# Rotating carrier slots for the DVE wait memsets and spread-out ACT scratch columns in a fused attention and LoRA block with hand-written semaphores

A Trainium2 kernel in raw Bass, reviewed for correctness before it was run.

## The reference

~~~python
import numpy as np
import jax
import jax.numpy as jnp
def _softmax(x, axis=-1):
    return jax.nn.softmax(x, axis=axis)
def _gelu(x):
    return jax.nn.gelu(x, approximate=True)
def _silu(x):
    return jax.nn.silu(x)
def _sigmoid(x):
    return jax.nn.sigmoid(x)
def _layernorm(x, axis=-1, eps=1e-05):
    m = jnp.mean(x, axis=axis, keepdims=True)
    v = jnp.var(x, axis=axis, keepdims=True)
    return (x - m) / jnp.sqrt(v + eps)
def _scatter_add(tgt, idx, src, axis=0):
    return tgt.at[idx].add(src)
def _segment_sum(src, seg, n):
    return jax.ops.segment_sum(src, seg, n)
kernel_name = 'mk_seq_preln_d1_jaxref_r8_961147'
def setup_inputs(seed: int=0):
    np.random.seed(seed)
    _w = jnp.asarray
    def _L0_attn_setup():
        import jax, jax.numpy as jnp
        import numpy as np
        import math
        B, S, DM = (1, 256, 512)
        H, HKV, HD = (32, 8, 128)
        EPS = 1e-06
        NEG_INF = -1e+30
        def _alibi_slopes(n_heads: int) -> np.ndarray:
            start = 2 ** (-2 ** (-(math.log2(n_heads) - 3)))
            return np.array([start * start ** i for i in range(n_heads)], dtype=np.float32)
        def _rmsnorm(t, w):
            tf = t.astype(jnp.float32)
            inv = jax.lax.rsqrt(jnp.mean(tf * tf, axis=-1, keepdims=True) + EPS)
            return (tf * inv * w).astype(t.dtype)
        key = jax.random.key(seed)
        ks = jax.random.split(key, 5)
        std = 0.02
        return {'x': jax.random.normal(ks[0], (B, S, DM), dtype=jnp.float32), 'Wq': jax.random.normal(ks[1], (H * HD, DM), dtype=jnp.float32) * std, 'Wk': jax.random.normal(ks[2], (HKV * HD, DM), dtype=jnp.float32) * std, 'Wv': jax.random.normal(ks[3], (HKV * HD, DM), dtype=jnp.float32) * std, 'Wo': jax.random.normal(ks[4], (H * HD, DM), dtype=jnp.float32).T * (std / math.sqrt(2 * 32)), 'q_norm_w': jnp.ones((HD,), dtype=jnp.float32), 'k_norm_w': jnp.ones((HD,), dtype=jnp.float32)}
    _L0_attn_in = _L0_attn_setup()
    def _L0_ffn_setup():
        import jax, jax.numpy as jnp
        import numpy as np
        ALPHA = 32
        R = 16
        SCALING = ALPHA / R
        key = jax.random.key(seed)
        k1, k2, k3, k4 = jax.random.split(key, 4)
        B_, S, D = (4, 256, 512)
        H, r, O = (8, R, 512)
        x = jax.random.normal(k1, (B_, S, D), dtype=jnp.float32)
        A = jax.random.normal(k2, (H, r, D), dtype=jnp.float32) * 0.02
        Bm = jax.random.normal(k3, (H, O, r), dtype=jnp.float32) * 0.02
        Wr = jax.random.normal(k4, (H, D), dtype=jnp.float32) * 0.02
        br = jnp.zeros((H,), dtype=jnp.float32)
        return {'x': x, 'A': A, 'B': Bm, 'Wr': Wr, 'br': br}
    _L0_ffn_in = _L0_ffn_setup()
    _d = {'L0_attn_x': _L0_attn_in['x'], 'L0_attn_Wq': _L0_attn_in['Wq'], 'L0_attn_Wk': _L0_attn_in['Wk'], 'L0_attn_Wv': _L0_attn_in['Wv'], 'L0_attn_Wo': _L0_attn_in['Wo'], 'L0_attn_q_norm_w': _L0_attn_in['q_norm_w'], 'L0_attn_k_norm_w': _L0_attn_in['k_norm_w'], 'L0_ffn_A': _L0_ffn_in['A'], 'L0_ffn_B': _L0_ffn_in['B'], 'L0_ffn_Wr': _L0_ffn_in['Wr'], 'L0_ffn_br': _L0_ffn_in['br']}
    _x0 = _d['L0_attn_x']
    _d['L0_attn_x'] = jax.random.normal(jax.random.fold_in(jax.random.key(seed), 1), (2, 1024, 512), dtype=_x0.dtype)
    del _x0
    return _d
def reference(L0_attn_x, L0_attn_Wq, L0_attn_Wk, L0_attn_Wv, L0_attn_Wo, L0_attn_q_norm_w, L0_attn_k_norm_w, L0_ffn_A, L0_ffn_B, L0_ffn_Wr, L0_ffn_br):
    def _L0_attn_ref(x, Wq, Wk, Wv, Wo, q_norm_w, k_norm_w):
        import jax, jax.numpy as jnp
        import numpy as np
        import math
        B, S, DM = (1, 256, 512)
        H, HKV, HD = (32, 8, 128)
        EPS = 1e-06
        NEG_INF = -1e+30
        def _alibi_slopes(n_heads: int) -> np.ndarray:
            start = 2 ** (-2 ** (-(math.log2(n_heads) - 3)))
            return np.array([start * start ** i for i in range(n_heads)], dtype=np.float32)
        def _rmsnorm(t, w):
            tf = t.astype(jnp.float32)
            inv = jax.lax.rsqrt(jnp.mean(tf * tf, axis=-1, keepdims=True) + EPS)
            return (tf * inv * w).astype(t.dtype)
        b, s, _ = x.shape
        G = H // HKV
        q = (x @ Wq.T).reshape(b, s, H, HD).transpose(0, 2, 1, 3)
        k = (x @ Wk.T).reshape(b, s, HKV, HD).transpose(0, 2, 1, 3)
        v = (x @ Wv.T).reshape(b, s, HKV, HD).transpose(0, 2, 1, 3)
        q = _rmsnorm(q, q_norm_w)
        k = _rmsnorm(k, k_norm_w)
        qg = q.reshape(b, HKV, G, s, HD)
        scores = jnp.einsum('bkgqd,bksd->bkgqs', qg, k) / math.sqrt(HD)
        slopes = jnp.asarray(_alibi_slopes(H)).reshape(HKV, G)
        pos = jnp.arange(s, dtype=jnp.float32)
        rel = pos[None, :] - pos[:, None]
        bias = jnp.where(rel > 0, NEG_INF, slopes[:, :, None, None] * rel)
        attn = jax.nn.softmax(scores + bias[None], axis=-1)
        out = jnp.einsum('bkgqs,bksd->bkgqd', attn, v)
        out = out.reshape(b, H, s, HD).transpose(0, 2, 1, 3).reshape(b, s, H * HD)
        return out @ Wo.T
    def _L0_ffn_ref(x, A, B, Wr, br):
        import jax, jax.numpy as jnp
        import numpy as np
        ALPHA = 32
        R = 16
        SCALING = ALPHA / R
        H = A.shape[0]
        router_logits = jnp.einsum('bsd,hd->bsh', x, Wr) + br
        scores = H * jax.nn.softmax(router_logits, axis=-1)
        low = jnp.einsum('bsd,hrd->bshr', x, A)
        out = jnp.einsum('bshr,hor,bsh->bso', low, B, scores)
        return SCALING * out
    x = L0_attn_x
    x = x + _L0_attn_ref(_layernorm(x, axis=-1), L0_attn_Wq, L0_attn_Wk, L0_attn_Wv, L0_attn_Wo, L0_attn_q_norm_w, L0_attn_k_norm_w)
    x = x + _L0_ffn_ref(_layernorm(x, axis=-1), L0_ffn_A, L0_ffn_B, L0_ffn_Wr, L0_ffn_br)
    return x
_drawn_inputs = setup_inputs
def setup_inputs(seed=0):
    import zlib
    import numpy as np
    out = dict(_drawn_inputs(seed))
    spreads = {'L0_attn_q_norm_w': (1.0, 0.6), 'L0_attn_k_norm_w': (1.0, 0.6), 'L0_ffn_br': (0.0, 0.1)}
    factors = {'L0_attn_Wq': 3.269, 'L0_attn_Wk': 3.268}
    for name, (base, spread) in spreads.items():
        noise = np.random.default_rng([zlib.crc32(name.encode()), seed]).standard_normal(out[name].shape)
        drawn = base * np.exp(spread * noise) if base else spread * noise
        out[name] = jnp.asarray(drawn.astype(out[name].dtype))
    for name, factor in factors.items():
        out[name] = (out[name] * factor).astype(out[name].dtype)
    return out
~~~

## The kernel before

This version failed with a data race:

~~~text
RaceCondition: Single-core race (core 0)
WRITE(scratch) without proper synchronization with prior op WRITE(scratch) which is DVE instruction #44, but this WRITE is only synchronized with DVE instructions through #41.
Prior Instruction I-1042 : DVE Memset wait:S[ln_stats]>=R[DVE_tmp_1039] out=[dt.float32@scratch_set:[[1, 128], [1, 1]]] mode=Const constant=0 
Current Instruction I-1047 : DVE Memset wait:S[ln_stats]>=R[DVE_tmp_1044] out=[dt.float32@scratch_set:[[1, 128], [1, 1]]] mode=Const constant=0 
~~~

~~~python
import math
from contextlib import ExitStack
import numpy as np
import concourse.bass as bass
from concourse import mybir
ALU = mybir.AluOpType
ACT = mybir.ActivationFunctionType
F32 = mybir.dt.float32
F32R = mybir.dt.float32r
P = 128
LN_EPS = 1e-5
RMS_EPS = 1e-6
NEG_INF = -1e30
LORA_SCALING = 32 / 16
BIG = 3e38
def alibi_slopes(n_heads):
    start = 2 ** (-2 ** (-(math.log2(n_heads) - 3)))
    return np.array([start * start ** i for i in range(n_heads)], dtype=np.float32)
def attention_lora_block(nc, x, Wq, Wk, Wv, Wo, q_norm_w, k_norm_w, A, B, Wr, br, out):
    NB, S, DM = x.shape
    HD = q_norm_w.shape[0]
    H = Wq.shape[0] // HD
    NG = Wk.shape[0] // HD
    G = H // NG
    NE, RK, _ = A.shape
    NT = S // P
    C = DM // P
    W512 = G * HD
    assert HD == P and W512 == 512 and DM == 512 and NE * RK == P and S == 1024
    slopes = alibi_slopes(H)
    RING = 3
    LAG = RING - 1
    PIECES = NT * (NT + 1) // 2
    COUNTS = {
        "turned": (3, NT, 2 * C + C // 2 + 2 + NT + PIECES, 2 * NT),
        "hi_done": (0, NT, 2 * C + C // 2 + 2 + NT + PIECES, 0),
        "lo_done": (3, NT, 2 * C + C // 2 + 2 + NT + PIECES, 2 * NT),
        "ln_stats": (0, NT, 0, NT), "ln_moments": (0, NT, 0, NT), "ln_var_eps": (0, 2, 0, 2),
        "ln_rstd": (0, 2, 0, 2), "xn_ready": (0, NT, 0, NT),
        "bias_ready": (0, 0, G, 0),
        "kv_full": (0, 0, NT // 2, 0), "kv_hi": (0, 0, NT // 2, 0), "kv_lo": (0, 0, NT // 2, 0),
        "k_sum_eps": (0, 0, 1, 0), "k_inv": (0, 0, 1, 0), "k_normed": (0, 0, 2, 0),
        "q_full": (0, 0, NT, 0), "q_squares": (0, 0, NT, 0), "q_sum_eps": (0, 0, NT, 0),
        "q_inv": (0, 0, NT, 0), "q_normed": (0, 0, NT, 0),
        "s_full": (0, 0, NT * G, 0), "s_max": (0, 0, NT * G, 0), "p_exp": (0, 0, NT * G, 0),
        "p_inv": (0, 0, 2 * NT, 0), "p_ready": (0, 0, NT * G, 0),
        "o_full": (0, 0, NT, 0), "o_hi": (0, 0, NT, 0), "o_lo": (0, 0, NT, 0),
        "y_full": (0, 0, NT, 0), "y_added": (0, 0, NT, 0),
        "f_full": (0, 0, 0, NT), "f_max": (0, 0, 0, NT), "f_exp": (0, 0, 0, NT), "f_inv": (0, 0, 0, NT),
        "f_gate": (0, 0, 0, NT), "f_low": (0, 0, 0, NT), "f_out": (0, 0, 0, NT), "f_added": (0, 0, 0, NT),
    }
    def ln_at(name, b):
        pro, ln, grp, ffn = COUNTS[name]
        return b * (ln + NG * grp + ffn) + pro
    def group_at(name, b, g):
        pro, ln, grp, ffn = COUNTS[name]
        return b * (ln + NG * grp + ffn) + g * grp + (pro + ln)
    def ffn_at(name, b):
        pro, ln, grp, ffn = COUNTS[name]
        return b * (ln + NG * grp + ffn) + (pro + ln + NG * grp)
    with ExitStack() as ctx:
        def sb(name, shape, dt=F32):
            return ctx.enter_context(nc.sbuf_tensor(name, shape, dt))
        def psum(name, shape):
            return ctx.enter_context(nc.psum_tensor(name, shape, F32))
        def sem(name):
            return ctx.enter_context(nc.semaphore(name))
        xnT_hi = sb("xnT_hi", [P, C, S], F32R)
        xnT_lo = sb("xnT_lo", [P, C, S], F32R)
        y = sb("y", [P, NT, DM])
        wqT_hi = sb("wqT_hi", [P, C, W512], F32R)
        wqT_lo = sb("wqT_lo", [P, C, W512], F32R)
        wkvT_hi = sb("wkvT_hi", [P, C, 2 * HD], F32R)
        wkvT_lo = sb("wkvT_lo", [P, C, 2 * HD], F32R)
        woT_hi = sb("woT_hi", [P, G, DM], F32R)
        woT_lo = sb("woT_lo", [P, G, DM], F32R)
        wq_raw = sb("wq_raw", [P, G, DM])
        wkv_raw = sb("wkv_raw", [P, 2, DM])
        wo_raw = sb("wo_raw", [P, C, W512])
        kT_hi = sb("kT_hi", [P, S], F32R)
        kT_lo = sb("kT_lo", [P, S], F32R)
        v_hi = sb("v_hi", [P, NT, HD], F32R)
        v_lo = sb("v_lo", [P, NT, HD], F32R)
        rel = sb("rel", [P, S])
        bias = sb("bias", [P, G, S])
        probs = sb("probs", [P, 2, G, S])
        qn = sb("qn", [P, G, HD])
        qT_hi = sb("qT_hi", [P, 2, G, P], F32R)
        qT_lo = sb("qT_lo", [P, 2, G, P], F32R)
        pT_hi = sb("pT_hi", [P, RING, G * P], F32R)
        pT_lo = sb("pT_lo", [P, RING, G * P], F32R)
        oT_hi = sb("oT_hi", [P, G, P], F32R)
        oT_lo = sb("oT_lo", [P, G, P], F32R)
        arT = sb("arT", [P, C, P + NE])
        bT = sb("bT", [P, DM])
        ident = sb("ident", [P, P])
        slope_row = sb("slope_row", [P, H])
        minus_half = sb("minus_half", [P, NT])
        ln_eps = sb("ln_eps", [P, NT // 2])
        rms_eps = sb("rms_eps", [P, NT])
        scratch = sb("scratch", [P, 1])
        wq_norm = sb("wq_norm", [P, 1])
        wk_norm = sb("wk_norm", [P, 1])
        wk_scaled = sb("wk_scaled", [P, 1])
        br_row = sb("br_row", [P, NE])
        stats = sb("stats", [P, NT, 6])
        moments = sb("moments", [P, NT, 2])
        var_eps = sb("var_eps", [P, NT])
        rstd = sb("rstd", [P, NT])
        k_sum = sb("k_sum", [P, NT])
        k_sum_eps_t = sb("k_sum_eps_t", [P, NT])
        k_inv_t = sb("k_inv_t", [P, NT])
        q_sum = sb("q_sum", [P, G])
        q_sum_eps_t = sb("q_sum_eps_t", [P, G])
        q_inv_t = sb("q_inv_t", [P, G])
        neg_max = sb("neg_max", [P, 2, G])
        p_sum = sb("p_sum", [P, 2, G])
        p_inv_t = sb("p_inv_t", [P, 2, G])
        f_neg_max = sb("f_neg_max", [P, NT])
        f_sum = sb("f_sum", [P, NT])
        f_inv_t = sb("f_inv_t", [P, NT])
        slots = probs[:].rearrange("p a h s -> p (a h) s")
        k_raw = slots[:, 0, :].rearrange("p (t d) -> p t d", d=HD)
        k_norm = slots[:, 1, :].rearrange("p (t d) -> p t d", d=HD)
        x_normed = slots[:, :, 0:DM]
        x_turned = slots[:, :, DM:2 * DM]
        low_gated = bias[:, 0, :].rearrange("p (t n) -> p t n", n=P)
        low_turned = bias[:, 1, :].rearrange("p (t n) -> p t n", n=P)
        a_raw = slots[:, 0, 0:DM]
        wr_raw = slots[0:NE, 1, 0:DM]
        b_raw = slots[:, 2, 0:DM].rearrange("p (o h r) -> p o h r", o=C, r=RK)
        f_logits, f_weights, f_gates = (
            bias[:, 2, i * NT * NE:(i + 1) * NT * NE].rearrange("p (t n) -> p t n", n=NE) for i in range(3))
        s_ps = psum("s_ps", [P, 1024])
        turn_ps = [psum(f"turn_ps{i}", [P, 512]) for i in range(RING)]
        q_ps = psum("q_ps", [P, 512])
        o_ps = psum("o_ps", [P, 512])
        y_ps = psum("y_ps", [P, 512])
        sems = {name: sem(name) for name in COUNTS}
        ident_ready = sem("ident_ready")
        rel_ready = sem("rel_ready")
        tables_ready = sem("tables_ready")
        wk_scaled_ready = sem("wk_scaled_ready")
        pool_step = sem("pool_step")
        small_loaded = sem("small_loaded")
        ffn_loaded = sem("ffn_loaded")
        x_loaded = [sem(f"x_loaded{i}") for i in range(NT // 2)]
        wkv_loaded = sem("wkv_loaded")
        wq_loaded = sem("wq_loaded")
        wo_loaded = sem("wo_loaded")
        stored = sem("stored")
        WKV0, WQ0, WO0, K0, Q0 = 0, C // 2, C // 2 + C, C // 2 + 2 * C, C // 2 + 2 * C + 2
        order = {("q", 0): Q0}
        n = Q0 + 1
        for s in range(NT + 1):
            if s:
                half = (s + 1) // 2
                for j in range(half):
                    order[("p", s - 1, j)] = n
                    n += 1
            if s < NT - 1:
                order[("q", s + 1)] = n
                n += 1
            if s:
                for j in range(half, s):
                    order[("p", s - 1, j)] = n
                    n += 1
        assert n == COUNTS["turned"][2]
        UNIT_X, UNIT_LOW, n = {}, {}, 0
        for i in range(NT + 3):
            if i < NT:
                UNIT_X[i], n = n, n + 1
            if 0 <= i - 3 < NT:
                UNIT_LOW[i - 3], n = n, n + 1
        def piece(s, j):
            return s * (s + 1) // 2 + j
        block = ctx.enter_context(nc.Block())
        @block.sync
        def _(sp):
            x_v = x.rearrange("b (t p) d -> b p t d", p=P)
            out_v = out.rearrange("b (t p) d -> b p t d", p=P)
            wq_v = Wq.rearrange("(g h p) d -> g p h d", h=G, p=P)
            wk_v = Wk.rearrange("(g p) d -> g p d", p=P)
            wv_v = Wv.rearrange("(g p) d -> g p d", p=P)
            wo_v = Wo.rearrange("(c p) (g n) -> g p c n", p=P, n=W512)
            def load_weights(g):
                sp.dma_start(wkv_raw[:, 0, :], wk_v[g]).then_inc(wkv_loaded, 16)
                sp.dma_start(wkv_raw[:, 1, :], wv_v[g]).then_inc(wkv_loaded, 16)
                sp.dma_start(wq_raw[:], wq_v[g]).then_inc(wq_loaded, 16)
                sp.dma_start(wo_raw[:], wo_v[g]).then_inc(wo_loaded, 16)
            def load_x(b):
                for i in range(NT // 2):
                    sp.dma_start(y[:, 2 * i:2 * i + 2, :], x_v[b, :, 2 * i:2 * i + 2, :]).then_inc(x_loaded[i], 16)
            def store(b):
                for t in range(NT):
                    sp.wait_ge(sems["f_added"], ffn_at("f_added", b) + t + 1)
                    sp.dma_start(out_v[b, :, t, :], y[:, t, :]).then_inc(stored, 16)
            load_x(0)
            load_weights(0)
            for b in range(NB):
                with sp.Fori(0, NG - 1) as g:
                    sp.wait_ge(sems["turned"], group_at("turned", b, g) + K0)
                    load_weights(g + 1)
                if b < NB - 1:
                    sp.wait_ge(sems["turned"], group_at("turned", b, NG - 1) + K0)
                    load_weights(0)
                store(b)
                sp.wait_ge(stored, 16 * NT * (b + 1))
                if b < NB - 1:
                    load_x(b + 1)
        @block.scalar
        def _(act):
            act.dma_start(a_raw, A.rearrange("h r d -> (h r) d")).then_inc(ffn_loaded, 16)
            act.dma_start(wr_raw, Wr).then_inc(ffn_loaded, 16)
            for o in range(C):
                act.dma_start(b_raw[:, o], B.rearrange("h (o p) r -> o p h r", p=P)[o]).then_inc(ffn_loaded, 16)
            act.dma_start(wq_norm[:], q_norm_w.rearrange("(p a) -> p a", a=1)).then_inc(small_loaded, 16)
            act.dma_start(wk_norm[:], k_norm_w.rearrange("(p a) -> p a", a=1)).then_inc(small_loaded, 16)
            act.dma_start(br_row[:], br.rearrange("(a n) -> a n", a=1).broadcast_to((P, NE))).then_inc(small_loaded, 16)
            act.wait_ge(small_loaded, 48)
            act.wait_ge(wk_scaled_ready, 1)
            def high(base, unit, target, source, scale=None):
                act.wait_ge(sems["turned"], base + unit + 1)
                if scale is None:
                    nc.scalar.activation(target, source, ACT.Copy).then_inc(sems["hi_done"], 1)
                else:
                    nc.scalar.activation(target, source, ACT.Copy, scale=scale).then_inc(sems["hi_done"], 1)
            with act.Fori(0, NB) as b:
                base = ln_at("turned", b)
                for t in range(NT):
                    high(base, t, xnT_hi[:, :, t * P:(t + 1) * P],
                         turn_ps[t % RING][:].rearrange("p (c n) -> p c n", c=C))
                with act.Fori(0, NG) as g:
                    def at(name):
                        return group_at(name, b, g)
                    base = at("turned")
                    def bank(unit):
                        return turn_ps[unit % RING][:]
                    def exp(s, h):
                        n = s * G + h
                        L = (s + 1) * P
                        act.wait_ge(sems["s_max"], at("s_max") + n + 1)
                        row = probs[:, s % 2, h, 0:L]
                        nc.scalar.activation(row, row, ACT.Exp, bias=neg_max[:, s % 2, h:h + 1], scale=-1.0,
                                             accum_out=p_sum[:, s % 2, h:h + 1]).then_inc(sems["p_exp"], 1)
                    def q_square(s):
                        act.wait_ge(sems["q_full"], at("q_full") + s + 1)
                        for h in range(G):
                            last = nc.scalar.activation(qn[:, h, :], q_ps[:, h * HD:(h + 1) * HD], ACT.Square,
                                                        accum_out=q_sum[:, h:h + 1])
                        last.then_inc(sems["q_squares"], 1)
                    def q_high(s):
                        unit = order[("q", s)]
                        high(base, unit, qT_hi[:, s % 2].rearrange("p h n -> p (h n)"), bank(unit), wq_norm[:])
                    def p_high(s, blocks):
                        for j in blocks:
                            unit = order[("p", s, j)]
                            high(base, unit, pT_hi[:, piece(s, j) % RING, :], bank(unit))
                    def o_high(s):
                        act.wait_ge(sems["o_full"], at("o_full") + s + 1)
                        nc.scalar.activation(oT_hi[:].rearrange("p h n -> p (h n)"), o_ps[:], ACT.Copy).then_inc(sems["o_hi"], 1)
                    for i in range(C // 2):
                        high(base, WKV0 + i, wkvT_hi[:, 2 * i:2 * i + 2, :].rearrange("p c n -> p (c n)"), bank(WKV0 + i))
                    for c in range(C):
                        high(base, WQ0 + c, wqT_hi[:, c, :], bank(WQ0 + c))
                    for i in range(NT // 2):
                        ps = (q_ps, o_ps)[i % 2][:].rearrange("p (t n) -> p t n", t=2)
                        act.wait_ge(sems["kv_full"], at("kv_full") + i + 1)
                        for t in range(2):
                            nc.scalar.activation(qn[:, t, :], ps[:, t, 0:HD], ACT.Square,
                                                 accum_out=k_sum[:, 2 * i + t:2 * i + t + 1])
                        nc.scalar.activation(v_hi[:, 2 * i:2 * i + 2, :], ps[:, :, HD:2 * HD], ACT.Copy).then_inc(sems["kv_hi"], 1)
                    for h in range(G):
                        high(base, WO0 + h, woT_hi[:, h, :], bank(WO0 + h))
                    q_square(0)
                    for i in range(2):
                        high(base, K0 + i, kT_hi[:, i * 512:(i + 1) * 512], bank(K0 + i), wk_scaled[:])
                    q_high(0)
                    for s in range(NT + 1):
                        half = (s + 1) // 2
                        if s < NT:
                            exp(s, 0)
                            exp(s, 1)
                        if s < NT - 1:
                            q_square(s + 1)
                        if s < NT:
                            exp(s, 2)
                        if s:
                            p_high(s - 1, range(half))
                        if s < NT - 1:
                            q_high(s + 1)
                        if s < NT:
                            exp(s, 3)
                        if s:
                            p_high(s - 1, range(half, s))
                            o_high(s - 1)
                for t in range(NT):
                    act.wait_ge(sems["f_max"], ffn_at("f_max", b) + t + 1)
                    nc.scalar.activation(f_weights[:, t, :], f_logits[:, t, :], ACT.Exp, bias=f_neg_max[:, t:t + 1],
                                         scale=-1.0, accum_out=f_sum[:, t:t + 1]).then_inc(sems["f_exp"], 1)
        @block.gpsimd
        def _(pool):
            nc.gpsimd.memset(ident[:], 0.0).then_inc(pool_step, 1)
            nc.gpsimd.iota(rel[:], [[1, S]], base=-(S - P), channel_multiplier=-1,
                           allow_small_or_imprecise_dtypes=True).then_inc(pool_step, 1)
            pool.wait_ge(pool_step, 2)
            nc.gpsimd.affine_select(out=ident[:], in_=ident[:], compare_op=ALU.not_equal, fill=1.0, base=0,
                                    pattern=[[-1, P]], channel_multiplier=1).then_inc(ident_ready, 1)
            nc.gpsimd.affine_select(out=rel[:], in_=rel[:], compare_op=ALU.is_ge, fill=NEG_INF, base=S - P,
                                    pattern=[[-1, S]], channel_multiplier=1).then_inc(rel_ready, 1)
            pool.wait_ge(rel_ready, 1)
            pool.wait_ge(tables_ready, 1)
            def inverse_root(base_eps, target, eps_t, source, eps, n, name_eps, name_out):
                nc.gpsimd.tensor_tensor(eps_t, source, eps, ALU.add).then_inc(sems[name_eps], 1)
                pool.wait_ge(sems[name_eps], base_eps + 1)
                nc.gpsimd.tensor_tensor(target, eps_t, minus_half[:, 0:n], ALU.pow).then_inc(sems[name_out], 1)
            def layer_norm(at):
                half = NT // 2
                for i in range(2):
                    r = slice(i * half, (i + 1) * half)
                    pool.wait_ge(sems["ln_moments"], at("ln_moments") + half * (i + 1))
                    inverse_root(at("ln_var_eps") + i, rstd[:, r], var_eps[:, r], moments[:, r, 1], ln_eps[:], half,
                                 "ln_var_eps", "ln_rstd")
            with pool.Fori(0, NB) as b:
                layer_norm(lambda name: ln_at(name, b))
                with pool.Fori(0, NG) as g:
                    def at(name):
                        return group_at(name, b, g)
                    def q_inverse(s):
                        pool.wait_ge(sems["q_squares"], at("q_squares") + s + 1)
                        inverse_root(at("q_sum_eps") + s, q_inv_t[:], q_sum_eps_t[:], q_sum[:], rms_eps[:, 0:G], G,
                                     "q_sum_eps", "q_inv")
                    def normalise(s, h):
                        L = (s + 1) * P
                        if h % 2 == 0:
                            pool.wait_ge(sems["p_inv"], at("p_inv") + 2 * s + h // 2 + 1)
                        row = probs[:, s % 2, h, 0:L]
                        nc.gpsimd.tensor_tensor(row, row, p_inv_t[:, s % 2, h:h + 1].to_broadcast((P, L)),
                                                ALU.mult).then_inc(sems["p_ready"], 1)
                    pool.wait_ge(sems["kv_full"], at("kv_full") + 1)
                    for h in range(G):
                        nc.gpsimd.tensor_tensor(bias[:, h, :], rel[:],
                                                slope_row[:, bass.ds(g * G + h, 1)].to_broadcast((P, S)),
                                                ALU.mult).then_inc(sems["bias_ready"], 1)
                    pool.wait_ge(sems["kv_hi"], at("kv_hi") + NT // 2)
                    inverse_root(at("k_sum_eps"), k_inv_t[:], k_sum_eps_t[:], k_sum[:], rms_eps[:], NT,
                                 "k_sum_eps", "k_inv")
                    q_inverse(0)
                    for s in range(NT + 1):
                        if s:
                            normalise(s - 1, 2)
                            normalise(s - 1, 3)
                        if s < NT - 1:
                            q_inverse(s + 1)
                        if s < NT:
                            normalise(s, 0)
                            normalise(s, 1)
                layer_norm(lambda name: ffn_at(name, b))
        @block.vector
        def _(dve):
            nc.vector.memset(minus_half[:], -0.5)
            nc.vector.memset(ln_eps[:], LN_EPS)
            nc.vector.memset(rms_eps[:], HD * RMS_EPS)
            for h in range(H):
                last = nc.vector.memset(slope_row[:, h:h + 1], float(slopes[h]))
            last.then_inc(tables_ready, 1)
            dve.wait_ge(small_loaded, 48)
            def alone():
                nc.vector.memset(scratch[:], 0.0)
            nc.vector.tensor_scalar(wk_scaled[:], wk_norm[:], math.sqrt(HD), None, ALU.mult).then_inc(wk_scaled_ready, 1)
            dve.wait_ge(wk_scaled_ready, 1)
            dve.wait_ge(sems["turned"], 1)
            nc.vector.tensor_copy(arT[:, :, 0:P], turn_ps[0][:].rearrange("p (c n) -> p c n", c=C)).then_inc(sems["lo_done"], 1)
            dve.wait_ge(sems["turned"], 2)
            nc.vector.tensor_copy(arT[:, :, P:P + NE], turn_ps[1][:, 0:C * NE].rearrange("p (c n) -> p c n", c=C)).then_inc(sems["lo_done"], 1)
            dve.wait_ge(sems["turned"], 3)
            nc.vector.tensor_copy(bT[:], turn_ps[2][:]).then_inc(sems["lo_done"], 1)
            def layer_norm(at, ready):
                half = NT // 2
                for i in range(2):
                    for t in range(i * half, (i + 1) * half):
                        ready(t)
                        nc.vector.bn_stats(stats[:, t, :], y[:, t, :]).then_inc(sems["ln_stats"], 1)
                    for t in range(i * half, (i + 1) * half):
                        dve.wait_ge(sems["ln_stats"], at("ln_stats") + t + 1)
                        alone()
                        nc.vector.bn_aggr(moments[:, t, :], stats[:, t, :]).then_inc(sems["ln_moments"], 1)
                for t in range(NT):
                    if t % half == 0:
                        dve.wait_ge(sems["ln_rstd"], at("ln_rstd") + t // half + 1)
                    nc.vector.tensor_scalar(x_normed[:, t, :], y[:, t, :], moments[:, t, 0:1], rstd[:, t:t + 1],
                                            ALU.subtract, ALU.mult).then_inc(sems["xn_ready"], 1)
            def low(base, unit, target, source, high, scale=None):
                dve.wait_ge(sems["hi_done"], base + unit + 1)
                if scale is None:
                    nc.vector.tensor_tensor(target, source, high.bitcast(F32), ALU.subtract).then_inc(sems["lo_done"], 1)
                else:
                    nc.vector.scalar_tensor_tensor(target, source, scale, high.bitcast(F32), ALU.mult,
                                                   ALU.subtract).then_inc(sems["lo_done"], 1)
            with dve.Fori(0, NB) as b:
                def x_ready(t):
                    if t % 2 == 0:
                        dve.wait_ge(x_loaded[t // 2], b * 16 + 16)
                layer_norm(lambda name: ln_at(name, b), x_ready)
                base = ln_at("hi_done", b)
                for t in range(NT):
                    cols = slice(t * P, (t + 1) * P)
                    low(base, t, xnT_lo[:, :, cols], turn_ps[t % RING][:].rearrange("p (c n) -> p c n", c=C),
                        xnT_hi[:, :, cols])
                with dve.Fori(0, NG) as g:
                    def at(name):
                        return group_at(name, b, g)
                    base = at("hi_done")
                    def bank(unit):
                        return turn_ps[unit % RING][:]
                    def score_max(s, h):
                        n = s * G + h
                        L = (s + 1) * P
                        if s == 0:
                            dve.wait_ge(sems["bias_ready"], at("bias_ready") + h + 1)
                        dve.wait_ge(sems["s_full"], at("s_full") + n + 1)
                        alone()
                        at_col = 512 * (h % 2) if L <= 512 else 0
                        nc.vector.tensor_tensor_reduce(
                            out=probs[:, s % 2, h, 0:L], in0=s_ps[:, at_col:at_col + L], in1=bias[:, h, S - L:S],
                            scale=-1.0, scalar=BIG, op0=ALU.add, op1=ALU.min,
                            accum_out=neg_max[:, s % 2, h:h + 1]).then_inc(sems["s_max"], 1)
                    def sum_inverse(s, i):
                        n = s * G + 2 * i + 1
                        dve.wait_ge(sems["p_exp"], at("p_exp") + n + 1)
                        nc.vector.reciprocal(p_inv_t[:, s % 2, 2 * i:2 * i + 2],
                                             p_sum[:, s % 2, 2 * i:2 * i + 2]).then_inc(sems["p_inv"], 1)
                    def q_normalise(s):
                        dve.wait_ge(sems["q_inv"], at("q_inv") + s + 1)
                        nc.vector.tensor_tensor(qn[:], q_ps[:].rearrange("p (h d) -> p h d", h=G),
                                                q_inv_t[:].unsqueeze(2).to_broadcast((P, G, HD)),
                                                ALU.mult).then_inc(sems["q_normed"], 1)
                    def q_low(s):
                        unit = order[("q", s)]
                        low(base, unit, qT_lo[:, s % 2].rearrange("p h n -> p (h n)"), bank(unit),
                            qT_hi[:, s % 2].rearrange("p h n -> p (h n)"), wq_norm[:])
                    def p_low(s, blocks):
                        for j in blocks:
                            unit = order[("p", s, j)]
                            r = piece(s, j) % RING
                            low(base, unit, pT_lo[:, r, :], bank(unit), pT_hi[:, r, :])
                    def o_low(s):
                        dve.wait_ge(sems["o_hi"], at("o_hi") + s + 1)
                        nc.vector.tensor_tensor(oT_lo[:].rearrange("p h n -> p (h n)"), o_ps[:],
                                                oT_hi[:].rearrange("p h n -> p (h n)").bitcast(F32),
                                                ALU.subtract).then_inc(sems["o_lo"], 1)
                    def add_y(s):
                        dve.wait_ge(sems["y_full"], at("y_full") + s + 1)
                        nc.vector.tensor_tensor(y[:, s, :], y_ps[:], y[:, s, :], ALU.add).then_inc(sems["y_added"], 1)
                    for i in range(C // 2):
                        low(base, WKV0 + i, wkvT_lo[:, 2 * i:2 * i + 2, :].rearrange("p c n -> p (c n)"), bank(WKV0 + i),
                            wkvT_hi[:, 2 * i:2 * i + 2, :].rearrange("p c n -> p (c n)"))
                    for c in range(C):
                        low(base, WQ0 + c, wqT_lo[:, c, :], bank(WQ0 + c), wqT_hi[:, c, :])
                    for i in range(NT // 2):
                        ps = (q_ps, o_ps)[i % 2][:].rearrange("p (t n) -> p t n", t=2)
                        dve.wait_ge(sems["kv_hi"], at("kv_hi") + i + 1)
                        nc.vector.tensor_copy(k_raw[:, 2 * i:2 * i + 2, :], ps[:, :, 0:HD])
                        nc.vector.tensor_tensor(v_lo[:, 2 * i:2 * i + 2, :], ps[:, :, HD:2 * HD],
                                                v_hi[:, 2 * i:2 * i + 2, :].bitcast(F32), ALU.subtract).then_inc(sems["kv_lo"], 1)
                    for h in range(G):
                        low(base, WO0 + h, woT_lo[:, h, :], bank(WO0 + h), woT_hi[:, h, :])
                    dve.wait_ge(sems["k_inv"], at("k_inv") + 1)
                    for i in range(2):
                        r = slice(i * NT // 2, (i + 1) * NT // 2)
                        nc.vector.tensor_tensor(k_norm[:, r, :], k_raw[:, r, :],
                                                k_inv_t[:, r].unsqueeze(2).to_broadcast((P, NT // 2, HD)),
                                                ALU.mult).then_inc(sems["k_normed"], 1)
                    q_normalise(0)
                    for i in range(2):
                        cols = slice(i * 512, (i + 1) * 512)
                        low(base, K0 + i, kT_lo[:, cols], bank(K0 + i), kT_hi[:, cols], wk_scaled[:])
                    q_low(0)
                    for s in range(NT + 1):
                        half = (s + 1) // 2
                        if s < NT:
                            score_max(s, 0)
                        if s:
                            sum_inverse(s - 1, 1)
                        if s >= 2:
                            add_y(s - 2)
                        if s < NT:
                            score_max(s, 1)
                            score_max(s, 2)
                            sum_inverse(s, 0)
                        if s < NT - 1:
                            q_normalise(s + 1)
                        if s:
                            p_low(s - 1, range(half))
                        if s < NT - 1:
                            q_low(s + 1)
                        if s < NT:
                            score_max(s, 3)
                        if s:
                            p_low(s - 1, range(half, s))
                            o_low(s - 1)
                    add_y(NT - 1)
                def fat(name):
                    return ffn_at(name, b)
                def y_ready(t):
                    if t == 0:
                        dve.wait_ge(sems["y_added"], fat("y_added"))
                layer_norm(fat, y_ready)
                for i in range(NT + 4):
                    if i < NT:
                        dve.wait_ge(sems["turned"], fat("turned") + UNIT_X[i] + 1)
                        nc.vector.tensor_copy(x_turned[:, i, :], turn_ps[UNIT_X[i] % RING][:]).then_inc(sems["lo_done"], 1)
                    if 0 <= i - 1 < NT:
                        t = i - 1
                        dve.wait_ge(sems["f_full"], fat("f_full") + t + 1)
                        alone()
                        nc.vector.tensor_tensor_reduce(
                            out=f_logits[:, t, :], in0=(q_ps, o_ps)[t % 2][:, P:P + NE], in1=br_row[:], scale=-1.0,
                            scalar=BIG, op0=ALU.add, op1=ALU.min, accum_out=f_neg_max[:, t:t + 1]).then_inc(sems["f_max"], 1)
                    if 0 <= i - 2 < NT:
                        t = i - 2
                        dve.wait_ge(sems["f_exp"], fat("f_exp") + t + 1)
                        nc.vector.reciprocal(f_inv_t[:, t:t + 1], f_sum[:, t:t + 1]).then_inc(sems["f_inv"], 1)
                        dve.wait_ge(sems["f_inv"], fat("f_inv") + t + 1)
                        nc.vector.tensor_scalar(f_gates[:, t, :], f_weights[:, t, :], f_inv_t[:, t:t + 1],
                                                NE * LORA_SCALING, ALU.mult, ALU.mult).then_inc(sems["f_gate"], 1)
                        dve.wait_ge(sems["f_gate"], fat("f_gate") + t + 1)
                        nc.vector.tensor_tensor(low_gated[:, t, :].rearrange("p (h r) -> p h r", r=RK),
                                                (q_ps, o_ps)[t % 2][:, 0:P].rearrange("p (h r) -> p h r", r=RK),
                                                f_gates[:, t, :].unsqueeze(2).to_broadcast((P, NE, RK)),
                                                ALU.mult).then_inc(sems["f_low"], 1)
                    if 0 <= i - 3 < NT:
                        t = i - 3
                        dve.wait_ge(sems["turned"], fat("turned") + UNIT_LOW[t] + 1)
                        nc.vector.tensor_copy(low_turned[:, t, :], turn_ps[UNIT_LOW[t] % RING][:, 0:P]).then_inc(sems["lo_done"], 1)
                    if 0 <= i - 4 < NT:
                        t = i - 4
                        dve.wait_ge(sems["f_out"], fat("f_out") + t + 1)
                        nc.vector.tensor_tensor(y[:, t, :], y_ps[:], y[:, t, :], ALU.add).then_inc(sems["f_added"], 1)
        @block.tensor
        def _(pe):
            def turn(base, unit, sources, start_free=None):
                if base is not None:
                    pe.wait_ge(sems["lo_done"], base + unit - RING + 1)
                width = sources[0].shape[0]
                for i, source in enumerate(sources):
                    last = nc.tensor.transpose(turn_ps[unit % RING][0:source.shape[1], i * width:(i + 1) * width],
                                               source, ident[0:width, 0:width])
                last.then_inc(sems["turned"], 1)
            def split_product(target, pairs, start=True, stop=True):
                for i, ((a_hi, a_lo), (b_hi, b_lo)) in enumerate(pairs):
                    for k, (a, m) in enumerate(((a_hi, b_hi), (a_hi, b_lo), (a_lo, b_hi))):
                        last = nc.tensor.matmul(target, a, m, start=start and i == 0 and k == 0,
                                                stop=stop and i == len(pairs) - 1 and k == 2)
                return last
            pe.wait_ge(ident_ready, 1)
            pe.wait_ge(ffn_loaded, 16 * (2 + C))
            turn(None, 0, [a_raw[:, c * P:(c + 1) * P] for c in range(C)])
            turn(None, 1, [wr_raw[:, c * P:(c + 1) * P] for c in range(C)])
            turn(None, 2, [b_raw[:, o].rearrange("p h r -> p (h r)") for o in range(C)])
            with pe.Fori(0, NB) as b:
                base = ln_at("lo_done", b)
                for t in range(NT):
                    pe.wait_ge(sems["xn_ready"], ln_at("xn_ready", b) + t + 1)
                    turn(base, t, [x_normed[:, t, c * P:(c + 1) * P] for c in range(C)])
                with pe.Fori(0, NG) as g:
                    def at(name):
                        return group_at(name, b, g)
                    base = at("lo_done")
                    loads = b * NG + g + 1
                    def q_product(s):
                        if s:
                            pe.wait_ge(sems["q_normed"], at("q_normed") + s)
                        tok = slice(s * P, (s + 1) * P)
                        split_product(q_ps[:], [((xnT_hi[:, c, tok], xnT_lo[:, c, tok]), (wqT_hi[:, c, :], wqT_lo[:, c, :]))
                                                for c in range(C)]).then_inc(sems["q_full"], 1)
                    def q_turn(s):
                        pe.wait_ge(sems["q_normed"], at("q_normed") + s + 1)
                        turn(base, order[("q", s)], [qn[:, h, :] for h in range(G)])
                    def scores(s, h):
                        L = (s + 1) * P
                        n = s * G + h
                        if h == 0:
                            pe.wait_ge(sems["lo_done"], base + order[("q", s)] + 1)
                        if L > 512:
                            pe.wait_ge(sems["s_max"], at("s_max") + n)
                        elif n >= 2:
                            pe.wait_ge(sems["s_max"], at("s_max") + n - 1)
                        for c in range(0, L, 512):
                            w = min(512, L - c)
                            at_col = 512 * (h % 2) if L <= 512 else c
                            last = split_product(s_ps[:, at_col:at_col + w],
                                                 [((qT_hi[:, s % 2, h, :], qT_lo[:, s % 2, h, :]),
                                                   (kT_hi[:, c:c + w], kT_lo[:, c:c + w]))])
                        last.then_inc(sems["s_full"], 1)
                    def values(s, j):
                        r = piece(s, j) % RING
                        pe.wait_ge(sems["lo_done"], base + order[("p", s, j)] + 1)
                        last = split_product(o_ps[:], [((v_hi[:, j, :], v_lo[:, j, :]), (pT_hi[:, r, :], pT_lo[:, r, :]))],
                                             start=j == 0, stop=j == s)
                        if j == s:
                            last.then_inc(sems["o_full"], 1)
                    def pieces(s, blocks):
                        for j in blocks:
                            if j == 0:
                                pe.wait_ge(sems["p_ready"], at("p_ready") + (s + 1) * G)
                            turn(base, order[("p", s, j)], [probs[:, s % 2, h, j * P:(j + 1) * P] for h in range(G)])
                            if j >= LAG:
                                values(s, j - LAG)
                        if s in [b_ for b_ in blocks] or (not blocks and s < 0):
                            for j in range(max(0, s + 1 - LAG), s + 1):
                                values(s, j)
                    def y_product(s):
                        pe.wait_ge(sems["o_lo"], at("o_lo") + s + 1)
                        if s:
                            pe.wait_ge(sems["y_added"], at("y_added") + s)
                        split_product(y_ps[:], [((oT_hi[:, h, :], oT_lo[:, h, :]), (woT_hi[:, h, :], woT_lo[:, h, :]))
                                                for h in range(G)]).then_inc(sems["y_full"], 1)
                    pe.wait_ge(wkv_loaded, 32 * loads)
                    for i in range(C // 2):
                        turn(base, WKV0 + i, [wkv_raw[:, m, c * P:(c + 1) * P] for c in (2 * i, 2 * i + 1) for m in range(2)])
                    pe.wait_ge(wq_loaded, 16 * loads)
                    for c in range(C):
                        turn(base, WQ0 + c, [wq_raw[:, h, c * P:(c + 1) * P] for h in range(G)])
                    for i in range(NT // 2):
                        if i == 0:
                            pe.wait_ge(sems["lo_done"], base + WKV0 + C // 2)
                        if i >= 2:
                            pe.wait_ge(sems["kv_lo"], at("kv_lo") + i - 1)
                        for t in range(2):
                            tok = slice((2 * i + t) * P, (2 * i + t + 1) * P)
                            last = split_product((q_ps, o_ps)[i % 2][:, t * 2 * HD:(t + 1) * 2 * HD],
                                                 [((xnT_hi[:, c, tok], xnT_lo[:, c, tok]), (wkvT_hi[:, c, :], wkvT_lo[:, c, :]))
                                                  for c in range(C)])
                        last.then_inc(sems["kv_full"], 1)
                    pe.wait_ge(wo_loaded, 16 * loads)
                    for h in range(G):
                        turn(base, WO0 + h, [wo_raw[:, c, h * P:(h + 1) * P] for c in range(C)])
                    pe.wait_ge(sems["kv_lo"], at("kv_lo") + NT // 2)
                    q_product(0)
                    for i in range(2):
                        pe.wait_ge(sems["k_normed"], at("k_normed") + i + 1)
                        turn(base, K0 + i, [k_norm[:, t, :] for t in range(4 * i, 4 * i + 4)])
                    q_turn(0)
                    for s in range(NT + 1):
                        half = (s + 1) // 2
                        if s < NT:
                            scores(s, 0)
                        if s >= 2:
                            y_product(s - 2)
                        if s < NT:
                            scores(s, 1)
                        if s < NT - 1:
                            q_product(s + 1)
                        if s < NT:
                            scores(s, 2)
                        if s:
                            pieces(s - 1, range(half))
                        if s < NT - 1:
                            q_turn(s + 1)
                        if s < NT:
                            scores(s, 3)
                        if s:
                            pieces(s - 1, range(half, s))
                    y_product(NT - 1)
                def fat(name):
                    return ffn_at(name, b)
                for i in range(NT + 4):
                    if i < NT:
                        pe.wait_ge(sems["xn_ready"], fat("xn_ready") + i + 1)
                        turn(fat("lo_done"), UNIT_X[i], [x_normed[:, i, c * P:(c + 1) * P] for c in range(C)])
                    if 0 <= i - 1 < NT:
                        t = i - 1
                        pe.wait_ge(sems["lo_done"], fat("lo_done") + UNIT_X[t] + 1)
                        if t >= 2:
                            pe.wait_ge(sems["f_low"], fat("f_low") + t - 1)
                        for c in range(C):
                            last = nc.tensor.matmul((q_ps, o_ps)[t % 2][:, 0:P + NE], x_turned[:, t, c * P:(c + 1) * P],
                                                    arT[:, c, :], start=c == 0, stop=c == C - 1)
                        last.then_inc(sems["f_full"], 1)
                    if 0 <= i - 3 < NT:
                        t = i - 3
                        pe.wait_ge(sems["f_low"], fat("f_low") + t + 1)
                        turn(fat("lo_done"), UNIT_LOW[t], [low_gated[:, t, :]])
                    if 0 <= i - 4 < NT:
                        t = i - 4
                        pe.wait_ge(sems["lo_done"], fat("lo_done") + UNIT_LOW[t] + 1)
                        if t:
                            pe.wait_ge(sems["f_added"], fat("f_added") + t)
                        nc.tensor.matmul(y_ps[:], low_turned[:, t, :], bT[:], start=True, stop=True).then_inc(sems["f_out"], 1)
_INS = ["L0_attn_x", "L0_attn_Wq", "L0_attn_Wk", "L0_attn_Wv", "L0_attn_Wo", "L0_attn_q_norm_w", "L0_attn_k_norm_w",
        "L0_ffn_A", "L0_ffn_B", "L0_ffn_Wr", "L0_ffn_br"]
def kernel(**inputs):
    import concourse.bacc as bacc
    from concourse.bass_utils import run_bass_kernel_spmd
    nc = bacc.Bacc("TRN2", target_bir_lowering=False, num_devices=1)
    arrays, args = {}, []
    for name in _INS:
        a = np.ascontiguousarray(inputs[name])
        arrays[f"in_{name}"] = a
        args.append(nc.dram_tensor(f"in_{name}", a.shape, mybir.dt.from_np(a.dtype), kind="ExternalInput").ap())
    shape = inputs["L0_attn_x"].shape
    args.append(nc.dram_tensor("out_0", shape, F32, kind="ExternalOutput").ap())
    attention_lora_block(nc, *args)
    return run_bass_kernel_spmd(nc, [arrays], core_ids=[0]).results[0]["out_0"]
~~~

## The change

The kernel runs pre-norm attention with ALiBi and grouped KV heads, followed by a gated LoRA mixture, on five engines with hand-counted semaphores. The small DVE memset that carries a wait ahead of `bn_aggr` and `tensor_tensor_reduce` now rotates through 16 scratch columns, so consecutive carriers no longer write the same bytes. The discarded squares of the K norm now alternate between two halves of `qn`, so that a half is rewritten only after the chain through PE and DVE has confirmed the earlier write.

~~~diff
--- before.py
+++ after.py
@@ -1,4 +1,5 @@
+import itertools
 import math
 from contextlib import ExitStack
 import numpy as np
 import concourse.bass as bass
@@ -27,8 +28,9 @@
     C = DM // P
     W512 = G * HD
     assert HD == P and W512 == 512 and DM == 512 and NE * RK == P and S == 1024
     slopes = alibi_slopes(H)
+    CARRIERS = 16
     RING = 3
     LAG = RING - 1
     PIECES = NT * (NT + 1) // 2
     COUNTS = {
@@ -97,9 +99,9 @@
         slope_row = sb("slope_row", [P, H])
         minus_half = sb("minus_half", [P, NT])
         ln_eps = sb("ln_eps", [P, NT // 2])
         rms_eps = sb("rms_eps", [P, NT])
-        scratch = sb("scratch", [P, 1])
+        scratch = sb("scratch", [P, CARRIERS, 1])
         wq_norm = sb("wq_norm", [P, 1])
         wk_norm = sb("wk_norm", [P, 1])
         wk_scaled = sb("wk_scaled", [P, 1])
         br_row = sb("br_row", [P, NE])
@@ -266,9 +268,9 @@
                     for i in range(NT // 2):
                         ps = (q_ps, o_ps)[i % 2][:].rearrange("p (t n) -> p t n", t=2)
                         act.wait_ge(sems["kv_full"], at("kv_full") + i + 1)
                         for t in range(2):
-                            nc.scalar.activation(qn[:, t, :], ps[:, t, 0:HD], ACT.Square,
+                            nc.scalar.activation(qn[:, 2 * (i % 2) + t, :], ps[:, t, 0:HD], ACT.Square,
                                                  accum_out=k_sum[:, 2 * i + t:2 * i + t + 1])
                         nc.scalar.activation(v_hi[:, 2 * i:2 * i + 2, :], ps[:, :, HD:2 * HD], ACT.Copy).then_inc(sems["kv_hi"], 1)
                     for h in range(G):
                         high(base, WO0 + h, woT_hi[:, h, :], bank(WO0 + h))
@@ -364,10 +366,11 @@
             for h in range(H):
                 last = nc.vector.memset(slope_row[:, h:h + 1], float(slopes[h]))
             last.then_inc(tables_ready, 1)
             dve.wait_ge(small_loaded, 48)
+            carriers = itertools.count()
             def alone():
-                nc.vector.memset(scratch[:], 0.0)
+                nc.vector.memset(scratch[:, next(carriers) % CARRIERS, :], 0.0)
             nc.vector.tensor_scalar(wk_scaled[:], wk_norm[:], math.sqrt(HD), None, ALU.mult).then_inc(wk_scaled_ready, 1)
             dve.wait_ge(wk_scaled_ready, 1)
             dve.wait_ge(sems["turned"], 1)
             nc.vector.tensor_copy(arT[:, :, 0:P], turn_ps[0][:].rearrange("p (c n) -> p c n", c=C)).then_inc(sems["lo_done"], 1)
~~~

## The check

The check is the build for the chip, then a run in the instruction-level simulator with its race detector on. The run must end, and the outputs must be finite and agree with the reference within bounds. The ways it can end:

A. it passes
B. a data race: two accesses to the same memory (SBUF, PSUM or DRAM) that nothing orders, a PSUM bank conflict among them
C. a semaphore race: a wait that different increments can meet, or an increment or clear that is not ordered with a wait and can change what the wait sees
D. deadlock or hang: instructions wait on each other for ever, whether the build finds the cycle, the simulator stops, or the run times out
E. NaN or inf turns up in an output or on the way
F. wrong values: finite, but they differ from the reference by more than the check allows
G. a read of memory that was never written or still holds another tile's data, or an access out of bounds
H. the build refuses the kernel: no space, an operand or instruction that the hardware rules do not allow, or a check of the builder such as low-precision accumulation
I. the chip stops the program with an error

## The review, before the run

**Carrier slots.** `next(carriers) % CARRIERS` is evaluated while the code is traced, so each call site has a fixed slot.
- The first layer norm takes 0–7, and the 32 calls of a group take 8–15, 0–15, 0–7. The second layer norm takes 8–15 and the FFN takes 0–7.
- A group trip ends on slot 7 and the next begins on 8, so reuse is 16 carriers apart.
- In a group, `s_full` for score n implies `s_max` of at least n-1, which orders far more than that distance.
- From the FFN to the next batch's layer norm, the `ln_stats` wait covers every DVE instruction of the FFN. The reported race is closed.

**`qn` junk squares.** Trip i=2 rewrites columns 0–1 after `kv_full` 3. PE posted that after `kv_lo` 1, which DVE posted after `kv_hi` 1, and ACT's first two squares precede that. Safe.

**Space.** The SBUF tensors sum to about 212,560 bytes per partition against roughly 212,992 usable. The change adds 60 bytes, so it is tight but fits. PSUM uses 2+3+3 banks.

**Layer norm.** `ln_stats`, `ln_moments`, `ln_var_eps` and `ln_rstd` advance by 8, 8, 2 and 2 per norm, as `COUNTS` says. DVE reads `moments` and `rstd` only after `ln_rstd`, which follows `ln_moments`. The overlay of `a_raw`, `wr_raw` and `b_raw` under `x_normed` is closed by `turned` reaching 3.

**Transpose ring.** This place deserves the least trust. `turn` waits with `pe.wait_ge(sems["lo_done"], base + unit - RING + 1)`, which assumes that the bank's last user was exactly three units earlier. The bank is `turn_ps[unit % RING]`, and `unit` restarts at 0 in each section. That holds across a boundary only if the section's unit count is a multiple of three or another wait drains the ring.

- Prologue to layer norm: 3 units. Safe.
- Group to group and group to FFN: 56 units, remainder 2. Before leaving, `y_product(NT - 1)` waits for the last `o_lo`, which DVE posts after every `p_low`. Safe.
- FFN to the next batch: 16 units, but the last matmul waits for `UNIT_LOW[7]`, the final unit. Safe.
- Layer norm to group 0: 8 units, remainder 2, and nothing drains the ring.

With numbers for b=0, g=0: `base` is 3+8=11, so unit `WKV0` = 0 waits for `lo_done` >= 9. That means three prologue units plus layer-norm units 0–5. The unit writes `turn_ps[0]`, whose last user is layer-norm unit 6, since 6 % 3 = 0. Unit 6 is released only at `lo_done` = 10.

Unit 1 repeats the fault: it waits for 10 and writes `turn_ps[1]`, still owned by layer-norm unit 7, which needs 11. Unit 2 waits for 11 and is safe.

The only other PE wait there is `pe.wait_ge(wkv_loaded, 32 * loads)`. It is fed by SP's initial loads and carries no DVE or ACT order. `xn_ready` comes from tensor_scalars that precede the `low` calls.

The PE transposes of `wkv_raw` are therefore unordered with ACT's `high` read and DVE's `low` read of unit 6. PE is released just as DVE moves from `low(5)` to `low(6)`, so a real overlap is likely. The Trainium skill's PSUM page also requires a semaphore between a TensorE write and a VectorE or ScalarE read of one bank and quadrant.

The diff does not touch this. The earlier run stopped at the second carrier memset, before PE got here. A detector that follows the exact semaphore increments will see the write as synchronised only through layer-norm unit 5.

**Other endings.** No wait exceeds its supply in the sections traced, so a hang is unlikely. Each wait counter has one producing engine or matched DMA totals. The earlier version already built and ran.

Chances: A 4%, B 90%, C 1%, D 1%, E 0.5%, F 1.5%, G 0.5%, H 1%, I 0.5%.

Forecast: B

## The result

The version failed with a data race.

~~~text
PsumBankConflict: PSUM bank conflict (core 0): PE WRITE(turn_ps0) and the earlier Activation READ(turn_ps0) both use PSUM bank 2, partitions 0-31, and nothing orders them: the earlier instruction is Activation instruction #16 and engine PE is only synchronized with Activation instructions through #15. Two engines may not access one 2048-byte PSUM bank within the same 32-partition quadrant at the same time, reads included and whether or not their bytes overlap (here partitions 0-127 on Activation and 0-127 on PE): the bank is one single-ported RAM per partition and the hardware does not arbitrate. On trn2 the NEFF runs to completion and NRT reports TRAINIUM_NC_ERROR_TYPE_PSUM_COLLISION (NRT_EXEC_COMPLETED_WITH_ERR, code 1004), a colliding read can return corrupted data and a colliding Activation or DVE write is mostly dropped; measured for every pairing of a PE write, an Activation read or write and a DVE read or write in one block, clean across quadrants and across banks. Order the two with a semaphore wait, or put them on different banks. (neuron-cc's scheduler fences such pairs, in a pass concourse does not run; Tile serializes the accesses to each PSUM bank.)
Prior Instruction I-210 : ACT Activation wait:S[turned]>=R[Activation_tmp_207] out=[dt.float32r@xnT_hi_set+768:[[4096, 128], [1024, 4], [1, 128]]] in=[dt.float32@turn_ps0_set:[[512, 128], [1, 512]], 0, 1, 0] func=ActivationFunctionType.Copy  update:S[hi_done]++1
Current Instruction I-2042 :  PE Matmult wait:S[lo_done]>=R[PE_tmp_2039] out=[dt.float32@turn_ps0_set:[[512, 128], [1, 128]]] in=[dt.float32@ident_set:[[128, 128], [1, 128]], dt.float32@wkv_raw_set:[[1024, 128], [1, 128]]] start_tensor_calc=True stop_tensor_calc=True is_transpose=True tile_size=(128, 128) tile_position=(0, 0) 
~~~

## The repair

A later version passed the same check. Against the failing version:

~~~diff
--- before.py
+++ after.py
@@ -544,7 +544,7 @@
         def _(pe):
             def turn(base, unit, sources, start_free=None):
                 if base is not None:
-                    pe.wait_ge(sems["lo_done"], base + unit - RING + 1)
+                    pe.wait_ge(sems["lo_done"], base + max(0, unit - RING + 1))
                 width = sources[0].shape[0]
                 for i, source in enumerate(sources):
                     last = nc.tensor.transpose(turn_ps[unit % RING][0:source.shape[1], i * width:(i + 1) * width],
~~~

## Why

The fault is in the PE helper `turn`, which the change does not touch. It waits with `pe.wait_ge(sems["lo_done"], base + unit - RING + 1)` and writes `turn_ps[unit % RING]`. The wait assumes that the bank's previous user came exactly three units earlier. `unit` restarts at 0 in every section, while `base` counts all `lo_done` increments before it. The assumption therefore holds across a section boundary only if the preceding section has a multiple of three units; at any other boundary something else has to drain the ring.

The layer norm has eight units. Its unit 6 uses `turn_ps[0]` and its unit 7 uses `turn_ps[1]`. For b=0, g=0, `group_at("lo_done", 0, 0)` is 3 + 8 = 11. Unit `WKV0` = 0 then waits for 11 + 0 - 3 + 1 = 9, which is three prologue copies plus layer-norm units 0 to 5. It writes `turn_ps[0]`, whose last user is unit 6, and that unit's `low` brings `lo_done` only to 10.

The message matches this.
- The prior instruction writes `xnT_hi_set+768`, and 768 = 6 * 128, so it is `high` for t = 6.
- ACT issues nine DMAs first, so that `high` is the sixteenth ACT instruction when both kinds are counted.
- `low` for unit 5 waits for `hi_done` 6. PE is therefore ordered only behind ACT's unit 5, which is #15.
- The current instruction is a transpose from `wkv_raw_set` into `turn_ps0`, the first transpose of unit 0.

The only other PE wait there, on `wkv_loaded`, carries DMA progress alone.

The repair changes the wait to `base + max(0, unit - RING + 1)`. Units 0 and 1 of a section now wait for `base`, here 11. By then every `low` of earlier sections is done, and each `low` follows its `high` through `hi_done`. Both the ACT and the DVE reads of the bank are therefore finished. Units 2 and later wait as before.

This is a cure, not a silenced check. It waits slightly longer than needed, since unit 0 required only 10, and it gives up a little overlap between the first layer norm and group 0. It adds no cycle, because the awaited increments come only from units that PE has already issued.

The other boundaries were safe before. At the end of a group, `values` waits for `lo_done` of every piece. At the end of the FFN, the last matmul waits for `UNIT_LOW[7]`.

The carrier slots, the `itertools` import and the `qn` columns have nothing to do with this failure. The passing version keeps them. The earlier run stopped at the second carrier memset: its prior write, DVE #44, is the first carrier by count. That is before any layer-norm transpose could run.

The run reports only the ACT pair. The DVE read of unit 6, the same fault at unit 1 with `turn_ps[1]`, and the same boundary in the second batch follow from the code but are not run.

## On a chip

Yes. The wait lets PE overwrite `turn_ps[0]` while ACT or DVE may still have to read layer-norm unit 6 from it, so `xnT_hi` or `xnT_lo` could be wrong, and the Trainium skill's PSUM page says such an overlap in one bank and quadrant raises `PSUM_COLLISION` with status 1004 and corrupts colliding reads. This rests on that page, the code and the tool message; nothing was run on a chip.

## The review in hindsight

The review was right in letter, cause and place. The deciding step was to ask who last used each bank at every section boundary, rather than trusting `unit - RING + 1`: "Layer norm to group 0: 8 units, remainder 2, and nothing drains the ring." It then put numbers to it, a wait for 9 where unit 6 is released only at 10. Its "synchronised only through layer-norm unit 5" is the tool's "only synchronized with Activation instructions through #15".

It also looked past the diff. The changed lines closed the reported race, and the review did not stop there, noting that the earlier run had ended before PE reached this code.

One support was less direct than it could be. For the end of a group it relied on `y_product(NT - 1)` and `o_lo`, although `values` already makes PE wait for `lo_done` of each piece. The conclusion there is the same.

## What to carry to other kernels

When a ring index restarts at zero in each section while the wait counts on from a running base, take each section's unit count modulo the ring depth. Where the remainder is not zero, find the wait that drains the ring at that boundary, or make the first units wait for the whole base, and check that the awaited semaphore is posted after every reader of the bank. After a race report is fixed, check the code that the stopped run never reached, because the first report may hide others.
